# A change to a kernel

A Trainium2 kernel in Tile. Each change is traced through the code before it is run; then its result is given, and at the end why.

## The reference

~~~python
import numpy as np
import jax
import jax.numpy as jnp
def _softmax(x, axis=-1):
    return jax.nn.softmax(x, axis=axis)
def _gelu(x):
    return jax.nn.gelu(x, approximate=True)
def _silu(x):
    return jax.nn.silu(x)
def _sigmoid(x):
    return jax.nn.sigmoid(x)
def _layernorm(x, axis=-1, eps=1e-05):
    m = jnp.mean(x, axis=axis, keepdims=True)
    v = jnp.var(x, axis=axis, keepdims=True)
    return (x - m) / jnp.sqrt(v + eps)
def _scatter_add(tgt, idx, src, axis=0):
    return tgt.at[idx].add(src)
def _segment_sum(src, seg, n):
    return jax.ops.segment_sum(src, seg, n)
kernel_name = 'mk_adaln_d1_jaxref_r4_bd6188'
def setup_inputs(seed: int=0):
    np.random.seed(seed)
    _w = jnp.asarray
    def _L0_attn_setup():
        import jax, jax.numpy as jnp
        import numpy as np
        D_MODEL = 256
        N_HEADS = 16
        SEQ_LEN = 512
        BATCH = 4
        D_HEAD = D_MODEL // N_HEADS
        key = jax.random.key(seed)
        ks = jax.random.split(key, 5)
        s = 1.0 / np.sqrt(D_MODEL)
        x = jax.random.normal(ks[0], (BATCH, SEQ_LEN, D_MODEL), dtype=jnp.float32)
        W_qkv = jax.random.uniform(ks[1], (3 * D_MODEL, D_MODEL), jnp.float32, -s, s)
        b_qkv = jax.random.uniform(ks[2], (3 * D_MODEL,), jnp.float32, -s, s)
        W_o = jax.random.uniform(ks[3], (D_MODEL, D_MODEL), jnp.float32, -s, s)
        b_o = jax.random.uniform(ks[4], (D_MODEL,), jnp.float32, -s, s)
        return {'x': x, 'W_qkv': W_qkv, 'b_qkv': b_qkv, 'W_o': W_o, 'b_o': b_o}
    _L0_attn_in = _L0_attn_setup()
    def _L0_ffn_setup():
        import jax, jax.numpy as jnp
        import numpy as np
        D_MODEL, D_FF, N_EXPERTS, TOP_K = (256, 512, 8, 2)
        B, S = (2, 512)
        key = jax.random.key(seed)
        k1, k2, k3, k4 = jax.random.split(key, 4)
        scale = 0.02
        return {'x': jax.random.normal(k1, (B, S, D_MODEL), dtype=jnp.float32), 'gate_w': jax.random.normal(k2, (D_MODEL, N_EXPERTS), dtype=jnp.float32) * scale, 'w1': jax.random.normal(k3, (N_EXPERTS, D_MODEL, D_FF), dtype=jnp.float32) * scale, 'w2': jax.random.normal(k4, (N_EXPERTS, D_FF, D_MODEL), dtype=jnp.float32) * scale}
    _L0_ffn_in = _L0_ffn_setup()
    _L0_c = _w((lambda *s: np.random.randn(*s).astype(np.float32) * 0.05)(4, 256))
    _L0_wmod = _w((lambda *s: np.random.randn(*s).astype(np.float32) * 0.05)(256, 6 * 256) * 256 ** (-0.5))
    _d = {'L0_attn_x': _L0_attn_in['x'], 'L0_attn_W_qkv': _L0_attn_in['W_qkv'], 'L0_attn_b_qkv': _L0_attn_in['b_qkv'], 'L0_attn_W_o': _L0_attn_in['W_o'], 'L0_attn_b_o': _L0_attn_in['b_o'], 'L0_ffn_gate_w': _L0_ffn_in['gate_w'], 'L0_ffn_w1': _L0_ffn_in['w1'], 'L0_ffn_w2': _L0_ffn_in['w2'], 'L0_c': _L0_c, 'L0_wmod': _L0_wmod}
    _x0 = _d['L0_attn_x']
    _d['L0_attn_x'] = jax.random.normal(jax.random.fold_in(jax.random.key(seed), 1), (4, 1024, 256), dtype=_x0.dtype)
    del _x0
    return _d
def reference(L0_attn_x, L0_attn_W_qkv, L0_attn_b_qkv, L0_attn_W_o, L0_attn_b_o, L0_ffn_gate_w, L0_ffn_w1, L0_ffn_w2, L0_c, L0_wmod):
    def _L0_attn_ref(x, W_qkv, b_qkv, W_o, b_o):
        import jax, jax.numpy as jnp
        import numpy as np
        D_MODEL = 256
        N_HEADS = 16
        SEQ_LEN = 512
        BATCH = 4
        D_HEAD = D_MODEL // N_HEADS
        b, t, d = x.shape
        qkv = x @ W_qkv.T + b_qkv
        qkv = qkv.reshape(b, t, 3, N_HEADS, D_HEAD)
        Q, K, V = jnp.moveaxis(qkv, 2, 0)
        Q = Q.transpose(0, 2, 1, 3)
        K = K.transpose(0, 2, 1, 3)
        V = V.transpose(0, 2, 1, 3)
        scores = jnp.einsum('bhqd,bhkd->bhqk', Q, K) / np.sqrt(D_HEAD)
        causal = jnp.triu(jnp.full((t, t), -jnp.inf, dtype=scores.dtype), k=1)
        attn = jax.nn.softmax(scores + causal, axis=-1)
        O = jnp.einsum('bhqk,bhkd->bhqd', attn, V)
        O = O.transpose(0, 2, 1, 3).reshape(b, t, d)
        return O @ W_o.T + b_o
    def _L0_ffn_ref(x, gate_w, w1, w2):
        import jax, jax.numpy as jnp
        import numpy as np
        D_MODEL, D_FF, N_EXPERTS, TOP_K = (256, 512, 8, 2)
        B, S = (2, 512)
        router_logits = jnp.einsum('bsd,de->bse', x, gate_w)
        top_logits, top_idx = jax.lax.top_k(router_logits, TOP_K)
        top_w = jax.nn.softmax(top_logits, axis=-1)
        combine = jnp.sum(jax.nn.one_hot(top_idx, N_EXPERTS, dtype=x.dtype) * top_w[..., None], axis=-2)
        h = jax.nn.silu(jnp.einsum('bsd,edf->ebsf', x, w1))
        y = jnp.einsum('ebsf,efd->ebsd', h, w2)
        out = jnp.einsum('ebsd,bse->bsd', y, combine)
        return out
    x = L0_attn_x
    mod = (_silu(L0_c) @ L0_wmod).reshape(L0_c.shape[0], 6, 1, -1)
    sa, ca, ga, sb, cb, gb = (mod[:, 0], mod[:, 1], mod[:, 2], mod[:, 3], mod[:, 4], mod[:, 5])
    ga = (2 * (ga >= 0) - 1) * jnp.maximum(jnp.abs(ga), 0.25)
    gb = (2 * (gb >= 0) - 1) * jnp.maximum(jnp.abs(gb), 0.25)
    h = _layernorm(x, axis=-1) * (1 + ca) + sa
    x = x + ga * _L0_attn_ref(h, L0_attn_W_qkv, L0_attn_b_qkv, L0_attn_W_o, L0_attn_b_o)
    h = _layernorm(x, axis=-1) * (1 + cb) + sb
    x = x + gb * _L0_ffn_ref(h, L0_ffn_gate_w, L0_ffn_w1, L0_ffn_w2)
    return x
_drawn_inputs = setup_inputs
def setup_inputs(seed=0):
    import zlib
    import numpy as np
    out = dict(_drawn_inputs(seed))
    spreads = {}
    factors = {'L0_attn_W_qkv': 7.467,
     'L0_attn_b_qkv': 8.0,
     'L0_attn_W_o': 5.903,
     'L0_attn_b_o': 21.513,
     'L0_ffn_gate_w': 4.912,
     'L0_ffn_w1': 4.274,
     'L0_ffn_w2': 4.233,
     'L0_c': 3.062,
     'L0_wmod': 3.011}
    for name, (base, spread) in spreads.items():
        noise = np.random.default_rng([zlib.crc32(name.encode()), seed]).standard_normal(out[name].shape)
        drawn = base * np.exp(spread * noise) if base else spread * noise
        out[name] = jnp.asarray(drawn.astype(out[name].dtype))
    for name, factor in factors.items():
        out[name] = (out[name] * factor).astype(out[name].dtype)
    return out
~~~

## The kernel

This version passes the check below. Parts that the changes do not touch are left out, as marked.

~~~python
from collections import deque
from contextlib import ExitStack
import concourse.bass as bass
import concourse.tile as tile
from concourse import mybir
from concourse.masks import make_identity
from concourse._compat import with_exitstack
F32 = mybir.dt.float32
I32 = mybir.dt.int32
AF = mybir.ActivationFunctionType
ALU = mybir.AluOpType
AX = mybir.AxisListType
PSUM = bass.MemoryType.PSUM
DRAM = bass.MemoryType.DRAM
P = 128
D = 256
NDC = D // P
H = 16
DH = D // H
HW = 32
NQD = H * HW // P
E = 8
FF = 512
NFC = FF // P
BLK = 256
FW = 8
RW = D + 2
EPS = 1e-5
MASKED = -3.0e38
SCALE = 1.0 / DH**0.5
def layer_norm_stats(nc, pool, x_b, eps, tag):
    nt = x_b.shape[1]
    mv = pool.tile([P, nt, 2], F32, tag=f"mv{tag}", name=f"mv{tag}")
    for t in range(nt):
        st = pool.tile([P, 6], F32, tag=f"st{tag}", name=f"st{tag}")
        nc.vector.bn_stats(st, x_b[:, t, :])
        nc.vector.bn_aggr(mv[:, t, :], st)
    ve = pool.tile([P, nt], F32, tag=f"ve{tag}", name=f"ve{tag}")
    nc.vector.tensor_scalar(ve, mv[:, :, 1], EPS, None, ALU.add)
    rs = pool.tile([P, nt], F32, tag=f"rs{tag}", name=f"rs{tag}")
    nc.scalar.activation(rs, mv[:, :, 1], AF.Sqrt, bias=eps)
    nc.vector.reciprocal(rs, rs)
    nw = pool.tile([P, nt], F32, tag=f"nw{tag}", name=f"nw{tag}")
# ... lines 44 to 48 left out
def normalized(nc, pool, x_b, mv, rs, half, tag):
    xn = pool.tile([P, 4, D], F32, tag=f"xn{tag}", name=f"xn{tag}")
    for i in range(4):
        t = 4 * half + i
        nc.vector.tensor_scalar(
            xn[:, i, :], x_b[:, t, :], mv[:, t, 0:1], rs[:, t : t + 1], ALU.subtract, ALU.mult
        )
    return xn
def transposed(nc, ps, xn, dc, ident, out, scale, bias):
    for i in range(4):
        nc.tensor.transpose(ps[:, i * P : (i + 1) * P], xn[:, i, dc * P : (dc + 1) * P], ident)
    nc.scalar.activation(out, ps, AF.Identity, bias=bias, scale=scale)
# ... lines 61 to 78 left out
):
    nc = tc.nc
    B, T, _ = x.shape
    NT = T // P
    NH = T // 512
    NTOK = B * T
    NB = (2 * NTOK - E) // BLK + E
    JUNK = E * NTOK
    const = ctx.enter_context(tc.tile_pool(name="const", bufs=1))
    xpool = ctx.enter_context(tc.tile_pool(name="xpool", bufs=1))
    dram = ctx.enter_context(tc.tile_pool(name="dram", bufs=1, space=DRAM))
    slots = dram.tile([JUNK + BLK, RW], F32, name="slots")
    results = dram.tile([2 * NTOK, D], F32, name="results")
    def ctile(shape, name, dtype=F32):
        return const.tile(shape, dtype, tag=name, name=name)
    xs = [xpool.tile([P, NT, D], F32, tag=f"x{b}", name=f"x{b}") for b in range(B)]
    x_view = x.rearrange("b (t p) d -> b p t d", p=P)
    out_view = out.rearrange("b (t p) d -> b p t d", p=P)
    for h in range(2):
        nc.sync.dma_start(out=xs[0][:, 4 * h : 4 * h + 4, :], in_=x_view[0, :, 4 * h : 4 * h + 4, :])
    ident = ctile([P, P], "ident")
    make_identity(nc, ident)
    sel = ctile([P, 4, HW], "sel")
    nc.gpsimd.memset(sel, 0.0)
    nc.gpsimd.affine_select(
        out=sel, in_=sel, compare_op=ALU.not_equal, fill=1.0, base=-DH,
        pattern=[[-HW, 4], [0, HW]], channel_multiplier=1,
    )
    cmask, kmask = ctile([P, P], "cmask"), ctile([P, P], "kmask")
    for mask, sign in ((cmask, 1), (kmask, -1)):
        nc.gpsimd.memset(mask, 0.0)
        nc.gpsimd.affine_select(
            out=mask, in_=mask, compare_op=ALU.is_ge, fill=MASKED, base=0,
            pattern=[[-sign, P]], channel_multiplier=sign,
        )
    lower, upto = ctile([P, E, E], "lower"), ctile([P, E, E], "upto")
    for mask, op in ((lower, ALU.is_gt), (upto, ALU.is_ge)):
        nc.gpsimd.memset(mask, 1.0)
        nc.gpsimd.affine_select(
            out=mask, in_=mask, compare_op=op, fill=0.0, base=0,
            pattern=[[1, E], [-1, E]], channel_multiplier=0,
        )
    before, ones = ctile([P, P], "before"), ctile([P, P], "ones")
# ... lines 122 to 125 left out
        pattern=[[1, P]], channel_multiplier=-1,
    )
    def counted(pattern, name, base=0, channel=0):
        shape = [P, *(n for _, n in pattern)]
        i = ctile(shape, name + "_i", I32)
        nc.gpsimd.iota(i, pattern=pattern, base=base, channel_multiplier=channel)
        f = ctile(shape, name)
        nc.gpsimd.tensor_copy(f, i)
        return i, f
# ... lines 135 to 139 left out
    cumt = ctile([P, NT + 1, E], "cumt")
    nc.gpsimd.memset(cumt, 0.0)
    eps = ctile([P, 1], "eps")
    nc.gpsimd.memset(eps, EPS)
    negmax = [ctile([P, 4, P], f"negmax{i}") for i in range(NH)]
    for t in negmax:
        nc.gpsimd.memset(t, 0.0)
    gates = ctile([P, B, 2, D], "gates")
    mods2 = ctile([P, B, 2, D], "mods2")
    top_w = ctile([P, B, 2, NT], "top_w")
    modT = ctile([P, 12, B], "modT")
    scale1 = ctile([P, 2, B], "scale1")
    gw = ctile([P, NDC, E], "gw")
    with tc.tile_pool(name="setup", bufs=1) as sp, tc.tile_pool(name="setup2", bufs=2) as sp2, tc.tile_pool(
        name="setup_ps", bufs=2, space=PSUM
    ) as sps:
        sc = sp.tile([P, NDC, B], F32, name="sc")
        nc.scalar.dma_start(out=sc, in_=cT.rearrange("(c p) b -> p c b", p=P))
        wm = sp.tile([P, NDC, 6 * D], F32, name="wm")
        nc.scalar.dma_start(out=wm, in_=wmod.rearrange("(c p) n -> p c n", p=P))
        nc.scalar.activation(sc, sc, AF.Silu)
        ps_m = sps.tile([P, 12, B], F32, name="ps_m")
        for n in range(12):
            for dc in range(NDC):
                nc.tensor.matmul(
                    ps_m[:, n, :], wm[:, dc, n * P : (n + 1) * P], sc[:, dc, :],
# ... lines 166 to 169 left out
        scb = sp.tile([P, NDC, B, P], F32, name="scb")
        nc.vector.tensor_copy(scb, sc.unsqueeze(3).to_broadcast([P, NDC, B, P]))
        for b in range(B):
            ps_g = sps.tile([P, 2, D], F32, name="ps_g")
# ... lines 174 to 179 left out
            g = sp2.tile([P, 2, D], F32, name="g")
            nc.scalar.copy(g, ps_g)
            sg = sp2.tile([P, 2, D], F32, name="sg")
# ... lines 183 to 186 left out
            ps_g = sps.tile([P, 2, D], F32, name="ps_g")
# ... lines 188 to 195 left out
    blank = dram.tile([P * FW, RW], F32, name="blank")
    with tc.tile_pool(name="fill", bufs=1) as fp:
        fill = fp.tile([P, FW, RW], F32, name="fill")
# ... lines 199 to 203 left out
    FILLS = list(range(0, JUNK + BLK, P * FW))
    def fill_slots(r):
        n = min(P * FW, JUNK + BLK - r)
        nc.sync.dma_start(
            out=slots[r : r + n, :].rearrange("(p j) d -> p j d", j=FW),
            in_=blank[0:n, :].rearrange("(p j) d -> p j d", j=FW),
        )
    with ExitStack() as actx:
        def pool(name, bufs, **kw):
            return actx.enter_context(tc.tile_pool(name=name, bufs=bufs, **kw))
        onp = pool("onp", 6)
        nrm = pool("nrm", 2)
        wgp = pool("wgp", 1)
        apool = pool("apool", 1)
        small = pool("small", 3)
        xnp = pool("xnp", 1)
        htp = pool("htp", 2)
        qkp = pool("qkp", 3)
        pp = pool("pp", 4)
        mdp = pool("mdp", 3)
        ps_sc = pool("ps_sc", 3, space=PSUM)
        ps_av = pool("ps_av", 1, space=PSUM)
        ps_mi = pool("ps_mi", 1, space=PSUM)
        def load(ap_in, shape, name, eng=nc.sync):
            t = apool.tile(shape, F32, tag=name, name=name)
            eng.dma_start(out=t, in_=ap_in)
            return t
        wq_s = load(wq.rearrange("(c p) n -> p c n", p=P), [P, NDC, NQD * P], "wq_s")
        wk_s = load(wk.rearrange("(c p) n -> p c n", p=P), [P, NDC, NQD * P], "wk_s")
        wv_s = load(wv.rearrange("(c p) n -> p c n", p=P), [P, NDC, D], "wv_s")
        bq_s = load(bq, [P, NQD], "bq_s", nc.scalar)
        bk_s = load(bk, [P, NQD], "bk_s", nc.scalar)
        bv_s = load(bv.partition_broadcast(P), [P, D], "bv_s", nc.scalar)
        for b in range(1, B):
            nc.sync.dma_start(out=xs[b], in_=x_view[b])
        wo_s = load(wo.rearrange("(q p) n -> p q n", p=P), [P, NQD, D], "wo_s")
        nc.sync.dma_start(out=gw, in_=gate_w.rearrange("(c p) e -> p c e", p=P))
        vaug = [apool.tile([P, NT, H, HW], F32, tag=f"vaug{i}", name=f"vaug{i}") for i in range(2)]
        for v in vaug:
            nc.gpsimd.memset(v[:, :, :, DH:HW], 1.0)
        st = {}
        def misc(early=False):
            if early:
                return ps_sc.tile([P, 2, 512], F32, tag="sc", name="ps_e")[:, 0, :]
            return ps_mi.tile([P, 512], F32, tag="mi", name="ps_mi")
        def ln_pieces(b, early=False):
            def begin():
                st["ln", b] = layer_norm_stats(nc, small, xs[b], eps, "a")
                st["hT", b] = htp.tile([P, NDC, T], F32, tag="hT", name="hT")
            def piece(half, dc):
                def run():
                    if dc == 0:
                        st["xn", b] = normalized(nc, xnp, xs[b], *st["ln", b], half, "a")
                    transposed(
                        nc, misc(early), st["xn", b], dc, ident,
                        st["hT", b][:, dc, half * 512 : (half + 1) * 512],
                        scale1[:, dc, b : b + 1], modT[:, dc, b : b + 1],
                    )
                return run
            return [begin] + [piece(h, dc) for h in range(NH) for dc in range(NDC)]
        def v_pieces(b, early=False):
            def piece(t):
                def run():
                    ps = misc(early)
                    for dc in range(NDC):
                        nc.tensor.matmul(
                            ps[:, 0:D], st["hT", b][:, dc, t * P : (t + 1) * P], wv_s[:, dc, :],
                            start=(dc == 0), stop=(dc == NDC - 1),
                        )
                    nc.vector.tensor_tensor(
                        vaug[b % 2][:, t, :, 0:DH],
                        ps[:, 0:D].rearrange("p (h d) -> p h d", d=DH),
                        bv_s.rearrange("p (h d) -> p h d", d=DH),
                        ALU.add,
                    )
                return run
            return [piece(t) for t in range(NT)]
        def qk_pieces(u, early=False):
            b, qd = divmod(u, NQD)
            def piece(which, half):
                def run():
                    if (which, u) not in st:
                        st[which, u] = qkp.tile([P, T], F32, tag=which, name=which)
                    w = wq_s if which == "qT" else wk_s
                    cols = slice(half * 512, (half + 1) * 512)
                    ps = misc(early)
                    for dc in range(NDC):
                        nc.tensor.matmul(
                            ps, w[:, dc, qd * P : (qd + 1) * P], st["hT", b][:, dc, cols],
                            start=(dc == 0), stop=(dc == NDC - 1),
                        )
                    if which == "qT":
                        nc.vector.tensor_scalar(
                            st[which, u][:, cols], ps, bq_s[:, qd : qd + 1], SCALE, ALU.add, ALU.mult
                        )
                    else:
                        nc.scalar.activation(
                            st[which, u][:, cols], ps, AF.Identity, bias=bk_s[:, qd : qd + 1], scale=1.0
                        )
                return run
            return [piece(w, half) for half in range(NH) for w in ("qT", "kT")]
        m_steps = [(qt, kb) for qt in range(NT) for kb in range(qt // 4 + 1)]
        def m_step(u, i):
            qt, kb = m_steps[i]
            last = kb == qt // 4
            n = (qt % 4 + 1) * P if last else 512
            qT, kT = st["qT", u], st["kT", u]
            for pr in range(2):
                if kb == 0:
                    md = mdp.tile([P, 2, P + 2], F32, tag=f"md{pr}", name=f"md{pr}")
                    st["md", pr] = md, 0
                md, have = st["md", pr]
                ps = ps_sc.tile([P, 2, 512], F32, tag="sc", name="ps_max")
                for jj in range(2):
                    r = HW * (2 * pr + jj)
                    nc.tensor.matmul(
                        ps[:, jj, 0:n], qT[r : r + DH, qt * P : (qt + 1) * P],
                        kT[r : r + DH, kb * 512 : kb * 512 + n], start=True, stop=True,
                    )
                free = n - P if last else n
                if free:
                    nc.vector.tensor_reduce(md[:, :, P + have], ps[:, :, 0:free], AX.X, ALU.max)
                    have += 1
                    st["md", pr] = md, have
                if last:
                    nc.vector.tensor_tensor(
                        md[:, :, 0:P], ps[:, :, free:n], cmask.unsqueeze(1).to_broadcast([P, 2, P]), ALU.add
                    )
                    r = HW * 2 * pr + DH
                    nc.vector.tensor_reduce(
                        negmax[qt // 4][:, qt % 4, r : r + HW + 1 : HW], md[:, :, 0 : P + have],
                        AX.X, ALU.max, negate=True,
                    )
        def max_rows(u, half, early=False):
            def run():
                ps = misc(early)
                for i in range(4):
                    nc.tensor.transpose(ps[:, i * P : (i + 1) * P], negmax[half][:, i, :], ident)
                q = st["qT", u][:, half * 512 : (half + 1) * 512]
                nc.vector.tensor_tensor(q, q, ps, ALU.add)
            return run
        s_steps = [(qb, kt) for qb in range(NH) for kt in range(4 * qb + 4)]
        def s_step(u, i):
            qb, kt = s_steps[i]
            r0 = max(0, kt - 4 * qb) * P
            n = 512 - r0
            qT, kT = st["qT", u], st["kT", u]
            pts = []
            for pr in range(2):
                ps = ps_sc.tile([P, 2, 512], F32, tag="sc", name="ps_s")
                for jj in range(2):
                    r = HW * (2 * pr + jj)
                    nc.tensor.matmul(
                        ps[:, jj, 0:n], kT[r : r + DH + 1, kt * P : (kt + 1) * P],
                        qT[r : r + DH + 1, qb * 512 + r0 : (qb + 1) * 512], start=True, stop=True,
                    )
                if kt >= 4 * qb:
                    nc.vector.tensor_tensor(
                        ps[:, :, 0:P], ps[:, :, 0:P], kmask.unsqueeze(1).to_broadcast([P, 2, P]), ALU.add
                    )
                pt = pp.tile([P, 2, 512], F32, tag="pt", name="pt")
                nc.scalar.activation(pt[:, :, 0:n], ps[:, :, 0:n], AF.Exp)
                pts.append(pt)
            return u, qb, kt, r0, pts
        def av_step(u, qb, kt, r0, pts):
            b, qd = divmod(u, NQD)
            if kt == 0:
                st["av"] = ps_av.tile([P, 512], F32, tag="av", name="av")
            av = st["av"]
            for j in range(4):
                nc.tensor.matmul(
                    av[HW * j : HW * (j + 1), r0:512], vaug[b % 2][:, kt, 4 * qd + j, :],
                    pts[j // 2][:, j % 2, 0 : 512 - r0], start=(kt == 0), stop=(kt == 4 * qb + 3),
                )
            if kt < 4 * qb + 3:
                return None
            ot = nrm.tile([P, 512], F32, tag="ot", name="ot")
            nc.vector.tensor_copy(ot, av)
            def run():
                if ("on", u) not in st:
                    st["on", u] = onp.tile([P, T], F32, tag="on", name="on")
                ps = misc()
                nc.tensor.matmul(ps, sel.rearrange("p j i -> p (j i)"), ot, start=True, stop=True)
                rec = nrm.tile([P, 512], F32, tag="rec", name="rec")
                nc.vector.reciprocal(rec, ps)
                nc.vector.tensor_tensor(st["on", u][:, qb * 512 : (qb + 1) * 512], ot, rec, ALU.mult)
            return run
        def gated_wo(b):
            def run():
                st["wg", b] = wgp.tile([P, NQD, D], F32, tag="wg", name="wg")
                nc.gpsimd.tensor_tensor(
                    st["wg", b], wo_s, gates[:, b, 0:1, :].to_broadcast([P, NQD, D]), ALU.mult
                )
            return run
        def wo_pieces(b):
            def piece(t):
                def run():
                    ps = misc()
                    for qd in range(NQD):
                        nc.tensor.matmul(
                            ps[:, 0:D], st["on", NQD * b + qd][:, t * P : (t + 1) * P], st["wg", b][:, qd, :],
                            start=(qd == 0), stop=(qd == NQD - 1),
                        )
                    nc.vector.tensor_tensor(xs[b][:, t, :], xs[b][:, t, :], ps[:, 0:D], ALU.add)
                return run
            return [piece(t) for t in range(NT)]
        for f in ln_pieces(0, True) + qk_pieces(0, True) + v_pieces(0, True) + qk_pieces(1, True):
            f()
        for i in range(len(m_steps)):
            m_step(0, i)
        max_rows(0, 0, True)()
        NU = B * NQD
        todo = deque([max_rows(0, 1)])
        pending = None
        def finish(av):
            run = av_step(*av)
            if run is not None:
                todo.appendleft(run)
        for u in range(NU):
            b, qd = divmod(u, NQD)
            if qd == 0 and b + 1 < B:
                todo.extend(ln_pieces(b + 1))
            if qd < 2 and b > 0:
                todo.extend(wo_pieces(b - 1)[4 * qd : 4 * qd + 4])
            if qd == 1 and b + 1 < B:
                todo.extend(v_pieces(b + 1))
            if qd == 2:
                todo.append(gated_wo(b))
            if u + 2 < NU:
                todo.extend(qk_pieces(u + 2))
            if u > 1:
                for r in FILLS[3 * (u - 2) : 3 * (u - 1)]:
                    fill_slots(r)
            for i in range(len(s_steps)):
                now = s_step(u, i)
                if u + 1 < NU:
                    m_step(u + 1, i)
                    if m_steps[i][0] == 4 and m_steps[i][1] == 0:
                        todo.appendleft(max_rows(u + 1, 0))
                if pending is not None:
                    finish(pending)
                pending = now
                for _ in range(-(-len(todo) // (len(s_steps) - i))):
                    todo.popleft()()
            if u + 1 < NU:
                todo.appendleft(max_rows(u + 1, 1))
        finish(pending)
        todo.extend(wo_pieces(B - 1))
        while todo:
            todo.popleft()()
    with ExitStack() as ectx:
        def pool(name, bufs, **kw):
            return ectx.enter_context(tc.tile_pool(name=name, bufs=bufs, **kw))
# ... lines 457 to 468 left out
        NJ = BLK // P
        st = {}
        def misc():
            return ps_x.tile([P, 512], F32, tag="x", name="ps_r")
        def route_pieces(b):
            def begin():
                st["ln2"] = layer_norm_stats(nc, rp, xs[b], eps, "b")
                st["hr"] = hrp.tile([P, NT, RW], F32, tag="hr", name="hr")
                st["lg"] = rp.tile([P, NT, E], F32, tag="lg", name="lg")
            def rows(half):
                def run():
                    mv, rs = st["ln2"]
                    for i in range(4):
                        t = 4 * half + i
                        row = st["hr"][:, t, 0:D]
                        nc.vector.scalar_tensor_tensor(
                            row, xs[b][:, t, :], mv[:, t, 0:1], mods2[:, b, 0, :], ALU.subtract, ALU.mult
                        )
                        nc.vector.scalar_tensor_tensor(
                            row, row, rs[:, t : t + 1], mods2[:, b, 1, :], ALU.mult, ALU.add
                        )
                return run
            def turned(half, dc):
                def run():
                    if dc == 0:
                        st["h2T"] = h2p.tile([P, NDC, 512], F32, tag="h2T", name="h2T")
                    ps = misc()
                    for i in range(4):
                        nc.tensor.transpose(
                            ps[:, i * P : (i + 1) * P], st["hr"][:, 4 * half + i, dc * P : (dc + 1) * P], ident
                        )
                    nc.scalar.copy(st["h2T"][:, dc, :], ps)
                return run
            def logits(half):
                def run():
                    ps = misc()
                    for i in range(4):
                        for dc in range(NDC):
                            nc.tensor.matmul(
                                ps[:, i * E : (i + 1) * E], st["h2T"][:, dc, i * P : (i + 1) * P], gw[:, dc, :],
                                start=(dc == 0), stop=(dc == NDC - 1),
                            )
                    nc.vector.tensor_copy(
                        st["lg"][:, 4 * half : 4 * half + 4, :],
                        ps[:, 0 : 4 * E].rearrange("p (i e) -> p i e", e=E),
                    )
# ... lines 515 to 519 left out
        def tmp(name, shape, dtype=F32):
            return rp.tile(shape, dtype, tag=name, name=name)
# ... lines 522 to 571 left out
        def send(b, k):
            hr = st["hr"]
            nc.vector.tensor_copy(hr[:, :, D].bitcast(I32), goes[k][:, b * NT : (b + 1) * NT])
            nc.vector.tensor_copy(hr[:, :, D + 1], top_w[:, b, k, :])
            for t in range(NT):
                sent = nc.gpsimd.indirect_dma_start(
                    out=slots, out_offset=bass.IndirectOffsetOnAxis(ap=st["slot"][:, k, t : t + 1], axis=0),
                    in_=hr[:, t, :], in_offset=None,
                ).ins
                tc.declare_no_dep(sent, group="sent", reason="no two tokens have the same slot")
                tc.add_to_no_dep_group("sent", sent)
# ... lines 583 to 585 left out
        ps = misc()[:, 0:E]
# ... lines 587 to 619 left out
        def fetch(i):
# ... lines 621 to 627 left out
            xb = xbp.tile([P, NJ, RW], F32, tag="xb", name="xb")
            nc.sync.dma_start(out=xb, in_=slots[bass.ds(r, BLK), :].rearrange("(p j) d -> p j d", j=NJ))
            wa = wp.tile([P, NDC, FF], F32, tag="wa", name="wa")
            nc.sync.dma_start(out=wa, in_=w1[bass.ds(e, 1)].rearrange("a (c p) f -> p (a c) f", p=P))
            wb = wp.tile([P, NFC, D], F32, tag="wb", name="wb")
            nc.sync.dma_start(out=wb, in_=w2[bass.ds(e, 1)].rearrange("a (c p) d -> p (a c) d", p=P))
            return xb, wa, wb
        def turned(xb):
            ps = ps_x.tile([P, NDC, BLK], F32, tag="x", name="ps_x")
            for dc in range(NDC):
                for j in range(NJ):
                    nc.tensor.transpose(ps[:, dc, j * P : (j + 1) * P], xb[:, j, dc * P : (dc + 1) * P], ident)
            xt = xtp.tile([P, NDC, BLK], F32, tag="xt", name="xt")
            nc.vector.tensor_copy(xt, ps)
            return xt
        def hidden(xt, w):
            hs = hp.tile([P, NFC, BLK], F32, tag="hs", name="hs")
            for f2 in range(NFC // 2):
                ps = ps_h.tile([P, 2, BLK], F32, tag="h", name="ps_h")
# ... lines 647 to 655 left out
        def answered(xb, hs, w):
            ps = ps_y.tile([P, NJ, D], F32, tag="y", name="ps_y")
# ... lines 658 to 663 left out
            y = yp.tile([P, NJ, D], F32, tag="y", name="y")
# ... lines 665 to 672 left out
        ready, last = None, None
# ... lines 674 to 684 left out
        def results_of(n):
            b, half = divmod(n, 2)
            y = op.tile([P, 2, 4, D], F32, tag="yy", name="yy")
            for k in range(2):
                r = k * NTOK + b * T + half * 512
                (nc.sync, nc.scalar)[k].dma_start(
                    out=y[:, k], in_=results[r : r + 512, :].rearrange("(t p) d -> p t d", p=P)
                )
            return y
# ... lines 694 to 707 left out
def kernel(**inputs):
# ... lines 709 to 712 left out
    def by_head(m):
        padded = np.zeros((H, HW, m.shape[1]), m.dtype)
        padded[:, :DH] = m.reshape(H, DH, -1)
        return padded
    w_qkv, b_qkv = a["attn_W_qkv"], a["attn_b_qkv"][:, None]
    bk = by_head(b_qkv[D : 2 * D])
    bk[:, DH] = 1.0
    wo = by_head(np.ascontiguousarray(a["attn_W_o"].T))
    wo[0, DH] = a["attn_b_o"]
# ... lines 722 to 738 left out
    for name, v in laid.items():
        v = np.ascontiguousarray(v)
        arrays[f"in_{name}_dram"] = v
        args.append(
            nc.dram_tensor(f"in_{name}_dram", v.shape, mybir.dt.from_np(v.dtype), kind="ExternalInput").ap()
        )
    args.append(nc.dram_tensor("out_0_dram", laid["x"].shape, F32, kind="ExternalOutput").ap())
# ... lines 746 to 750 left out
~~~

## The check

Each version is built for the chip and then run in the instruction-level simulator with its race detector on. The run must end, and the outputs must be finite and agree with the reference within bounds. A version can fail by a data race, a semaphore race, a deadlock, NaN or inf, wrong values, a read of memory that it has not written, or a refusal by the build. The simulator fills memory that was never written with NaN and refuses most reads of bytes that still belong to an earlier tile. Tile gives a tile its slot at its first write; tiles of one tag take their slots in the order in which the code first writes them, while other ready work may be reordered; a deadlock over slots is found when the kernel is built. The race detector takes semaphore waits and drains, with what follows from them, as order. Queue order serves between TensorE's matmuls and transposes, except in the row-tile case below; on another engine it does not order a compute instruction's write after an earlier compute instruction's read, whatever the distance. It also counts as data races, when nothing orders them, two engines on one PSUM bank and 32-partition quadrant, reads included; two matmuls from different row tiles of one tiling mode into one bank and quadrant; and two Pool instructions in which different Q7 cores both read or both write the same 16 partitions, the cores being counted from each operand's start partition. A wait on an engine's compute instruction covers its earlier compute instructions. Most reads of SBUF or PSUM bytes last written under another tensor's name are refused, padding included.

## Change 1, to the kernel above

~~~diff
--- before.py
+++ after.py
@@ -98,19 +98,25 @@
         nc.sync.dma_start(out=xs[0][:, 4 * h : 4 * h + 4, :], in_=x_view[0, :, 4 * h : 4 * h + 4, :])
     ident = ctile([P, P], "ident")
     make_identity(nc, ident)
-    sel = ctile([P, 4, HW], "sel")
-    nc.gpsimd.memset(sel, 0.0)
+    extra = ctile([P, 1], "extra")
+    nc.gpsimd.memset(extra, 0.0)
+    for j in range(4):
+        nc.gpsimd.affine_select(
+            out=extra, in_=extra, compare_op=ALU.not_equal, fill=-1.0, base=-HW * j - DH,
+            pattern=[[0, 1]], channel_multiplier=1,
+        )
+    kmask = ctile([P, P], "kmask")
+    nc.gpsimd.memset(kmask, 0.0)
     nc.gpsimd.affine_select(
-        out=sel, in_=sel, compare_op=ALU.not_equal, fill=1.0, base=-DH,
-        pattern=[[-HW, 4], [0, HW]], channel_multiplier=1,
+        out=kmask, in_=kmask, compare_op=ALU.is_ge, fill=MASKED, base=0, pattern=[[1, P]],
+        channel_multiplier=-1,
     )
-    cmask, kmask = ctile([P, P], "cmask"), ctile([P, P], "kmask")
-    for mask, sign in ((cmask, 1), (kmask, -1)):
-        nc.gpsimd.memset(mask, 0.0)
-        nc.gpsimd.affine_select(
-            out=mask, in_=mask, compare_op=ALU.is_ge, fill=MASKED, base=0,
-            pattern=[[-sign, P]], channel_multiplier=sign,
-        )
+    cmask = ctile([P, 512], "cmask")
+    nc.gpsimd.memset(cmask, 0.0)
+    nc.gpsimd.affine_select(
+        out=cmask[:, 512 - P : 512], in_=cmask[:, 512 - P : 512], compare_op=ALU.is_ge, fill=MASKED,
+        base=0, pattern=[[-1, P]], channel_multiplier=1,
+    )
     lower, upto = ctile([P, E, E], "lower"), ctile([P, E, E], "upto")
     for mask, op in ((lower, ALU.is_gt), (upto, ALU.is_ge)):
         nc.gpsimd.memset(mask, 1.0)
@@ -141,15 +147,13 @@
     nc.gpsimd.memset(cumt, 0.0)
     eps = ctile([P, 1], "eps")
     nc.gpsimd.memset(eps, EPS)
-    negmax = [ctile([P, 4, P], f"negmax{i}") for i in range(NH)]
-    for t in negmax:
-        nc.gpsimd.memset(t, 0.0)
     gates = ctile([P, B, 2, D], "gates")
     mods2 = ctile([P, B, 2, D], "mods2")
     top_w = ctile([P, B, 2, NT], "top_w")
     modT = ctile([P, 12, B], "modT")
     scale1 = ctile([P, 2, B], "scale1")
     gw = ctile([P, NDC, E], "gw")
+    wq_s, wk_s = ctile([P, NDC, D], "wq_s"), ctile([P, NDC, D], "wk_s")
     with tc.tile_pool(name="setup", bufs=1) as sp, tc.tile_pool(name="setup2", bufs=2) as sp2, tc.tile_pool(
         name="setup_ps", bufs=2, space=PSUM
     ) as sps:
@@ -157,6 +161,10 @@
         nc.scalar.dma_start(out=sc, in_=cT.rearrange("(c p) b -> p c b", p=P))
         wm = sp.tile([P, NDC, 6 * D], F32, name="wm")
         nc.scalar.dma_start(out=wm, in_=wmod.rearrange("(c p) n -> p c n", p=P))
+        for w, w_s in ((wq, wq_s), (wk, wk_s)):
+            padded = sp2.tile([P, NDC, H, HW], F32, name="padded")
+            nc.sync.dma_start(out=padded, in_=w.rearrange("(c p) (h w) -> p c h w", p=P, w=HW))
+            nc.gpsimd.tensor_copy(w_s.rearrange("p c (h d) -> p c h d", d=DH), padded[:, :, :, 0:DH])
         nc.scalar.activation(sc, sc, AF.Silu)
         ps_m = sps.tile([P, 12, B], F32, name="ps_m")
         for n in range(12):
@@ -211,36 +219,53 @@
     with ExitStack() as actx:
         def pool(name, bufs, **kw):
             return actx.enter_context(tc.tile_pool(name=name, bufs=bufs, **kw))
-        onp = pool("onp", 6)
+        apool = pool("apool", 1)
+        ocp = pool("ocp", 2)
         nrm = pool("nrm", 2)
         wgp = pool("wgp", 1)
-        apool = pool("apool", 1)
         small = pool("small", 3)
         xnp = pool("xnp", 1)
-        htp = pool("htp", 2)
-        qkp = pool("qkp", 3)
-        pp = pool("pp", 4)
-        mdp = pool("mdp", 3)
+        htp = pool("htp", 1)
+        qkc = pool("qkc", 2)
+        pp = pool("pp", 6)
+        mxp = pool("mxp", 3)
+        dnp = actx.enter_context(tc.tile_pool(name="dnp", bufs=3, space=DRAM))
         ps_sc = pool("ps_sc", 3, space=PSUM)
         ps_av = pool("ps_av", 1, space=PSUM)
         ps_mi = pool("ps_mi", 1, space=PSUM)
+        def atile(shape, name):
+            return apool.tile(shape, F32, tag=name, name=name)
         def load(ap_in, shape, name, eng=nc.sync):
-            t = apool.tile(shape, F32, tag=name, name=name)
+            t = atile(shape, name)
             eng.dma_start(out=t, in_=ap_in)
             return t
-        wq_s = load(wq.rearrange("(c p) n -> p c n", p=P), [P, NDC, NQD * P], "wq_s")
-        wk_s = load(wk.rearrange("(c p) n -> p c n", p=P), [P, NDC, NQD * P], "wk_s")
+        bq_s, bk_s = atile([P, 2], "bq_s"), atile([P, 2], "bk_s")
+        for src, dst in ((bq, bq_s), (bk, bk_s)):
+            for a in range(2):
+                for j in range(4):
+                    r = 64 * a + DH * j
+                    nc.scalar.dma_start(out=dst[r : r + DH, :], in_=src[HW * j : HW * j + DH, a : NQD : 2])
         wv_s = load(wv.rearrange("(c p) n -> p c n", p=P), [P, NDC, D], "wv_s")
-        bq_s = load(bq, [P, NQD], "bq_s", nc.scalar)
-        bk_s = load(bk, [P, NQD], "bk_s", nc.scalar)
         bv_s = load(bv.partition_broadcast(P), [P, D], "bv_s", nc.scalar)
         for b in range(1, B):
             nc.sync.dma_start(out=xs[b], in_=x_view[b])
-        wo_s = load(wo.rearrange("(q p) n -> p q n", p=P), [P, NQD, D], "wo_s")
+        wo_s = atile([P, 2, D], "wo_s")
+        for h in range(H):
+            r = DH * (h % 8)
+            nc.sync.dma_start(out=wo_s[r : r + DH, h // 8, :], in_=wo[HW * h : HW * h + DH, :])
+        bo_s = load(wo[DH : DH + 1, :].to_broadcast([P, D]), [P, D], "bo_s")
         nc.sync.dma_start(out=gw, in_=gate_w.rearrange("(c p) e -> p c e", p=P))
-        vaug = [apool.tile([P, NT, H, HW], F32, tag=f"vaug{i}", name=f"vaug{i}") for i in range(2)]
+        vaug = [atile([P, NT, H, HW], f"vaug{i}") for i in range(2)]
         for v in vaug:
             nc.gpsimd.memset(v[:, :, :, DH:HW], 1.0)
+        qTs = [atile([P, T], f"qT{i}") for i in range(3)]
+        kTs = [atile([P, T], f"kT{i}") for i in range(3)]
+        for i in range(3):
+            nc.gpsimd.memset(qTs[i], 0.0)
+            nc.scalar.copy(kTs[i], extra.to_broadcast([P, T]))
+        unused = atile([P, 512], "unused")
+        zrows = dnp.tile([4, T], F32, tag="zrows", name="zrows")
+        nc.sync.dma_start(out=zrows, in_=qTs[0][0:4, :])
         st = {}
         def misc(early=False):
             if early:
@@ -278,95 +303,98 @@
                     )
                 return run
             return [piece(t) for t in range(NT)]
-        def qk_pieces(u, early=False):
-            b, qd = divmod(u, NQD)
+        def qk_pieces(b, c, early=False):
             def piece(which, half):
                 def run():
-                    if (which, u) not in st:
-                        st[which, u] = qkp.tile([P, T], F32, tag=which, name=which)
-                    w = wq_s if which == "qT" else wk_s
+                    if half == 0:
+                        st[which, b, c] = qkc.tile([P, T], F32, tag=which, name=which)
+                    w = wq_s if which == "qc" else wk_s
                     cols = slice(half * 512, (half + 1) * 512)
                     ps = misc(early)
                     for dc in range(NDC):
                         nc.tensor.matmul(
-                            ps, w[:, dc, qd * P : (qd + 1) * P], st["hT", b][:, dc, cols],
+                            ps, w[:, dc, c * P : (c + 1) * P], st["hT", b][:, dc, cols],
                             start=(dc == 0), stop=(dc == NDC - 1),
                         )
-                    if which == "qT":
+                    if which == "qc":
                         nc.vector.tensor_scalar(
-                            st[which, u][:, cols], ps, bq_s[:, qd : qd + 1], SCALE, ALU.add, ALU.mult
+                            st[which, b, c][:, cols], ps, bq_s[:, c : c + 1], SCALE, ALU.add, ALU.mult
                         )
                     else:
                         nc.scalar.activation(
-                            st[which, u][:, cols], ps, AF.Identity, bias=bk_s[:, qd : qd + 1], scale=1.0
+                            st[which, b, c][:, cols], ps, AF.Identity, bias=bk_s[:, c : c + 1], scale=1.0
                         )
                 return run
-            return [piece(w, half) for half in range(NH) for w in ("qT", "kT")]
+            return [piece(w, half) for half in range(NH) for w in ("qc", "kc")]
+        def spread(u):
+            def run():
+                b, qd = divmod(u, NQD)
+                nc.sync.dma_start(out=qTs[u % 3][DH : P : HW, :], in_=zrows)
+                for src, dst in ((st["qc", b, qd // 2], qTs[u % 3]), (st["kc", b, qd // 2], kTs[u % 3])):
+                    for j in range(4):
+                        r = 64 * (qd % 2) + DH * j
+                        nc.sync.dma_start(out=dst[HW * j : HW * j + DH, :], in_=src[r : r + DH, :])
+            return run
         m_steps = [(qt, kb) for qt in range(NT) for kb in range(qt // 4 + 1)]
-        def m_step(u, i):
+        def m_step(u, i, pr):
             qt, kb = m_steps[i]
-            last = kb == qt // 4
+            half = qt // 4
+            last = kb == half
             n = (qt % 4 + 1) * P if last else 512
-            qT, kT = st["qT", u], st["kT", u]
-            for pr in range(2):
-                if kb == 0:
-                    md = mdp.tile([P, 2, P + 2], F32, tag=f"md{pr}", name=f"md{pr}")
-                    st["md", pr] = md, 0
-                md, have = st["md", pr]
-                ps = ps_sc.tile([P, 2, 512], F32, tag="sc", name="ps_max")
-                for jj in range(2):
-                    r = HW * (2 * pr + jj)
-                    nc.tensor.matmul(
-                        ps[:, jj, 0:n], qT[r : r + DH, qt * P : (qt + 1) * P],
-                        kT[r : r + DH, kb * 512 : kb * 512 + n], start=True, stop=True,
-                    )
-                free = n - P if last else n
-                if free:
-                    nc.vector.tensor_reduce(md[:, :, P + have], ps[:, :, 0:free], AX.X, ALU.max)
-                    have += 1
-                    st["md", pr] = md, have
-                if last:
-                    nc.vector.tensor_tensor(
-                        md[:, :, 0:P], ps[:, :, free:n], cmask.unsqueeze(1).to_broadcast([P, 2, P]), ALU.add
-                    )
-                    r = HW * 2 * pr + DH
-                    nc.vector.tensor_reduce(
-                        negmax[qt // 4][:, qt % 4, r : r + HW + 1 : HW], md[:, :, 0 : P + have],
-                        AX.X, ALU.max, negate=True,
-                    )
+            qT, kT = qTs[u % 3], kTs[u % 3]
+            ps = ps_sc.tile([P, 2, 512], F32, tag="sc", name="ps_max")
+            for jj in range(2):
+                r = HW * (2 * pr + jj)
+                nc.tensor.matmul(
+                    ps[:, jj, 0:n], qT[r : r + HW, qt * P : (qt + 1) * P],
+                    kT[r : r + HW, kb * 512 : kb * 512 + n], start=True, stop=True,
+                )
+            if not last:
+                st["mf", pr] = mxp.tile([P, 2], F32, tag=f"mf{pr}", name=f"mf{pr}")
+                nc.vector.tensor_reduce(st["mf", pr], ps, AX.X, ALU.max)
+                return
+            if ("mx", u, half) not in st:
+                st["mx", u, half] = mxp.tile([P, 4, 4], F32, tag="mx", name="mx")
+            for jj in range(2):
+                nc.vector.tensor_tensor_reduce(
+                    out=unused[:, 0:n], in0=ps[:, jj, 0:n], in1=cmask[:, 512 - n : 512], scale=1.0,
+                    scalar=st["mf", pr][:, jj : jj + 1] if kb else MASKED, op0=ALU.add, op1=ALU.max,
+                    accum_out=st["mx", u, half][:, 2 * pr + jj, qt % 4 : qt % 4 + 1],
+                )
         def max_rows(u, half, early=False):
             def run():
-                ps = misc(early)
-                for i in range(4):
-                    nc.tensor.transpose(ps[:, i * P : (i + 1) * P], negmax[half][:, i, :], ident)
-                q = st["qT", u][:, half * 512 : (half + 1) * 512]
-                nc.vector.tensor_tensor(q, q, ps, ALU.add)
+                ps = misc(early)[0:16, 0:P]
+                nc.tensor.transpose(ps, st["mx", u, half].rearrange("p j i -> p (j i)"), ident)
+                rows = mxp.tile([16, P], F32, tag="rows", name="rows")
+                nc.scalar.copy(rows, ps)
+                nc.sync.dma_start(
+                    out=qTs[u % 3][DH : P : HW, half * 512 : (half + 1) * 512], in_=rows
+                )
             return run
         s_steps = [(qb, kt) for qb in range(NH) for kt in range(4 * qb + 4)]
-        def s_step(u, i):
+        def s_step(u, i, pr):
             qb, kt = s_steps[i]
             r0 = max(0, kt - 4 * qb) * P
             n = 512 - r0
-            qT, kT = st["qT", u], st["kT", u]
-            pts = []
-            for pr in range(2):
-                ps = ps_sc.tile([P, 2, 512], F32, tag="sc", name="ps_s")
-                for jj in range(2):
-                    r = HW * (2 * pr + jj)
-                    nc.tensor.matmul(
-                        ps[:, jj, 0:n], kT[r : r + DH + 1, kt * P : (kt + 1) * P],
-                        qT[r : r + DH + 1, qb * 512 + r0 : (qb + 1) * 512], start=True, stop=True,
-                    )
-                if kt >= 4 * qb:
-                    nc.vector.tensor_tensor(
-                        ps[:, :, 0:P], ps[:, :, 0:P], kmask.unsqueeze(1).to_broadcast([P, 2, P]), ALU.add
-                    )
-                pt = pp.tile([P, 2, 512], F32, tag="pt", name="pt")
-                nc.scalar.activation(pt[:, :, 0:n], ps[:, :, 0:n], AF.Exp)
-                pts.append(pt)
-            return u, qb, kt, r0, pts
-        def av_step(u, qb, kt, r0, pts):
+            qT, kT = qTs[u % 3], kTs[u % 3]
+            ps = ps_sc.tile([P, 2, 512], F32, tag="sc", name="ps_s")
+            for jj in range(2):
+                r = HW * (2 * pr + jj)
+                nc.tensor.matmul(
+                    ps[:, jj, 0:n], kT[r : r + HW, kt * P : (kt + 1) * P],
+                    qT[r : r + HW, qb * 512 + r0 : (qb + 1) * 512], start=True, stop=True,
+                )
+            if kt >= 4 * qb:
+                nc.vector.tensor_tensor(
+                    ps[:, :, 0:P], ps[:, :, 0:P], kmask.unsqueeze(1).to_broadcast([P, 2, P]), ALU.add
+                )
+            pt = pp.tile([P, 2, 512], F32, tag="pt", name="pt")
+            nc.scalar.activation(pt[:, :, 0:n], ps[:, :, 0:n], AF.Exp)
+            return pt
+        def av_step(u, i, pts):
             b, qd = divmod(u, NQD)
+            qb, kt = s_steps[i]
+            r0 = max(0, kt - 4 * qb) * P
             if kt == 0:
                 st["av"] = ps_av.tile([P, 512], F32, tag="av", name="av")
             av = st["av"]
@@ -376,78 +404,114 @@
                     pts[j // 2][:, j % 2, 0 : 512 - r0], start=(kt == 0), stop=(kt == 4 * qb + 3),
                 )
             if kt < 4 * qb + 3:
-                return None
+                return []
+            cols = slice(qb * 512, (qb + 1) * 512)
             ot = nrm.tile([P, 512], F32, tag="ot", name="ot")
-            nc.vector.tensor_copy(ot, av)
-            def run():
-                if ("on", u) not in st:
-                    st["on", u] = onp.tile([P, T], F32, tag="on", name="on")
-                ps = misc()
-                nc.tensor.matmul(ps, sel.rearrange("p j i -> p (j i)"), ot, start=True, stop=True)
+            nc.scalar.copy(ot, av)
+            if ("oc", b) not in st:
+                st["oc", b] = ocp.tile([P, 2, T], F32, tag="oc", name="oc")
+            oc = st["oc", b][:, qd // 2, :]
+            at = 64 * (qd % 2)
+            sums = nrm.tile([P, 16], F32, tag="sums", name="sums")
+            nc.sync.dma_start(out=sums, in_=ot[DH : P : HW, :])
+            for j in range(4):
+                r = at + DH * j
+                nc.sync.dma_start(out=oc[r : r + DH, cols], in_=ot[HW * j : HW * j + DH, :])
+            def invert():
+                nc.vector.reciprocal(sums, sums)
+                inv = dnp.tile([4, 512], F32, tag="inv", name="inv")
+                nc.sync.dma_start(out=inv.rearrange("j (c i) -> (j c) i", i=16), in_=sums)
                 rec = nrm.tile([P, 512], F32, tag="rec", name="rec")
-                nc.vector.reciprocal(rec, ps)
-                nc.vector.tensor_tensor(st["on", u][:, qb * 512 : (qb + 1) * 512], ot, rec, ALU.mult)
-            return run
+                nc.sync.dma_start(
+                    out=rec[at : at + 64, :], in_=inv.unsqueeze(1).to_broadcast([4, DH, 512])
+                )
+                st["rec", u, qb] = rec
+            def divide():
+                rec = st.pop(("rec", u, qb))
+                nc.gpsimd.tensor_tensor(
+                    oc[at : at + 64, cols], oc[at : at + 64, cols], rec[at : at + 64, :], ALU.mult
+                )
+            return [invert, divide]
         def gated_wo(b):
             def run():
-                st["wg", b] = wgp.tile([P, NQD, D], F32, tag="wg", name="wg")
+                st["wg", b] = wgp.tile([P, 2, D], F32, tag="wg", name="wg")
                 nc.gpsimd.tensor_tensor(
-                    st["wg", b], wo_s, gates[:, b, 0:1, :].to_broadcast([P, NQD, D]), ALU.mult
-                )
+                    st["wg", b], wo_s, gates[:, b, 0:1, :].to_broadcast([P, 2, D]), ALU.mult
+                )
+                bg = wgp.tile([P, D], F32, tag="bg", name="bg")
+                nc.gpsimd.tensor_tensor(bg, bo_s, gates[:, b, 0, :], ALU.mult)
+                for t in range(NT):
+                    nc.gpsimd.tensor_tensor(xs[b][:, t, :], xs[b][:, t, :], bg, ALU.add)
             return run
         def wo_pieces(b):
             def piece(t):
                 def run():
                     ps = misc()
-                    for qd in range(NQD):
+                    for c in range(2):
                         nc.tensor.matmul(
-                            ps[:, 0:D], st["on", NQD * b + qd][:, t * P : (t + 1) * P], st["wg", b][:, qd, :],
-                            start=(qd == 0), stop=(qd == NQD - 1),
+                            ps[:, 0:D], st["oc", b][:, c, t * P : (t + 1) * P], st["wg", b][:, c, :],
+                            start=(c == 0), stop=(c == 1),
                         )
                     nc.vector.tensor_tensor(xs[b][:, t, :], xs[b][:, t, :], ps[:, 0:D], ALU.add)
                 return run
             return [piece(t) for t in range(NT)]
-        for f in ln_pieces(0, True) + qk_pieces(0, True) + v_pieces(0, True) + qk_pieces(1, True):
+        for f in (
+            ln_pieces(0, True) + qk_pieces(0, 0, True) + [spread(0)] + qk_pieces(0, 1, True)
+            + [spread(1)] + v_pieces(0, True)
+        ):
             f()
         for i in range(len(m_steps)):
-            m_step(0, i)
+            for pr in range(2):
+                m_step(0, i, pr)
         max_rows(0, 0, True)()
         NU = B * NQD
         todo = deque([max_rows(0, 1)])
+        soon = deque()
         pending = None
+        step = 0
         def finish(av):
-            run = av_step(*av)
-            if run is not None:
-                todo.appendleft(run)
+            for k, f in enumerate(av_step(*av)):
+                soon.append((step + 2 + 2 * k, f))
         for u in range(NU):
             b, qd = divmod(u, NQD)
+            if u + 2 < NU:
+                todo.append(spread(u + 2))
+            if qd == 1 and b > 0:
+                todo.extend(wo_pieces(b - 1))
             if qd == 0 and b + 1 < B:
                 todo.extend(ln_pieces(b + 1))
-            if qd < 2 and b > 0:
-                todo.extend(wo_pieces(b - 1)[4 * qd : 4 * qd + 4])
             if qd == 1 and b + 1 < B:
+                todo.extend(qk_pieces(b + 1, 0))
+            if qd == 2 and b + 1 < B:
                 todo.extend(v_pieces(b + 1))
+            if qd == 3 and b + 1 < B:
+                todo.extend(qk_pieces(b + 1, 1))
             if qd == 2:
                 todo.append(gated_wo(b))
-            if u + 2 < NU:
-                todo.extend(qk_pieces(u + 2))
-            if u > 1:
-                for r in FILLS[3 * (u - 2) : 3 * (u - 1)]:
-                    fill_slots(r)
+            fills = deque(FILLS[3 * (u - 2) : 3 * (u - 1)] if u > 1 else [])
             for i in range(len(s_steps)):
-                now = s_step(u, i)
-                if u + 1 < NU:
-                    m_step(u + 1, i)
-                    if m_steps[i][0] == 4 and m_steps[i][1] == 0:
-                        todo.appendleft(max_rows(u + 1, 0))
+                pts = []
+                for pr in range(2):
+                    pts.append(s_step(u, i, pr))
+                    if u + 1 < NU:
+                        m_step(u + 1, i, 1 - pr)
+                if u + 1 < NU and m_steps[i] == (4, 0):
+                    todo.appendleft(max_rows(u + 1, 0))
                 if pending is not None:
                     finish(pending)
-                pending = now
+                pending = u, i, pts
+                while soon and soon[0][0] <= step:
+                    soon.popleft()[1]()
                 for _ in range(-(-len(todo) // (len(s_steps) - i))):
                     todo.popleft()()
+                if i % 4 == 1 and fills:
+                    fill_slots(fills.popleft())
+                step += 1
             if u + 1 < NU:
                 todo.appendleft(max_rows(u + 1, 1))
         finish(pending)
+        while soon:
+            soon.popleft()[1]()
         todo.extend(wo_pieces(B - 1))
         while todo:
             todo.popleft()()
~~~

### Trace

1. Hunks in order:
   - Constants: `sel` is replaced by `extra` [P,1]. `kmask` is rebuilt and `cmask` widens to [P,512].
   - `negmax` goes, and `wq_s`, `wk_s` become constants of 256 columns.
   - Setup: DMA into `padded`, then a Pool copy that drops the padding.
   - Pools: `onp`, `qkp`, `mdp` go. `ocp`, `qkc`, `mxp` and the DRAM pool `dnp` come, `htp` is 1, `pp` is 6.
   - Loads: `bq_s`, `bk_s`, `wo_s`, `bo_s`, three persistent `qTs`/`kTs`, `unused`, `zrows`.
   - `qk_pieces` makes compact chunks, `spread` places heads on 32-row strips by DMA, `m_step` uses `tensor_tensor_reduce`, `max_rows` sends row 16 of each strip by DMA.
   - `av_step` moves outputs and sums by DMA, and `invert` and `divide` follow through `soon`. `gated_wo` adds the bias on Pool. The main loop is reordered.

2. Masks and `extra`. `cmask[:, 512 - P : 512]` keeps `p - i >= 0`, as before, and `kmask` keeps `i - p >= 0`. `extra` gets -1 where `p - 32j - 16 == 0`, and 0 elsewhere. Each `affine_select` works in place on all 128 partitions. `sel` has no printed user left. This closes.

3. Head layout. Compact column `h*16+d` puts head 4qd+j in chunk `qd // 2`, row `64*(qd%2)+16j`. `bq_s` takes `src[HW*j : HW*j+DH, a:NQD:2]`, so column c holds qd = 2c+a, which matches. `spread` reads `src[r : r + DH, :]` with that same r. `wo_s` uses `DH * (h % 8)` and `h // 8`, and `oc` uses `64 * (qd % 2) + DH * j` and `qd // 2`. For h = 7 (qd 1, j 3) every formula gives row 112, chunk 0.

4. Unwritten bytes? The strips use 32 contraction rows. Rows 17–31 of `qTs` come from the memset and those of `kTs` from `nc.scalar.copy(kTs[i], extra.to_broadcast([P, T]))`, so both are zero. Row 16 of a strip is zero in q until `max_rows`, so 0 × -1 leaves the max pass unchanged. Later it subtracts the max. `zrows` is written from a zeroed `qTs[0]` before `spread(0)`.

5. Max pass. `nc.vector.tensor_tensor_reduce` reads one PSUM operand, `ps[:, jj, 0:n]`, and SBUF `cmask`, and writes SBUF. That satisfies the one-PSUM-input limit the Trainium skill gives for VectorE. For step (4,0), n = 512 goes into `mf`. Step (4,1) takes n = 128 with `mf` as seed, and for kb 0 alone the seed is MASKED. All 16 columns of `mx` for a half are written before `max_rows`, which is queued at step (4,0) for half 0 and after the loop for half 1. Transposed row `j*4+i` lands at strip j, column `128i+p`, by flat order of 2048 elements. The sides have shapes [16,128] and [4,512]. The Trainium skill does not say the two sides of a DMA must have one shape, and its descriptor measurements include sides split differently. This stays a small doubt.

6. PSUM. `ps[:, jj, ...]` is one bank per row tile, and `pr` changes the tile. A slot goes back to another row tile only after VectorE or ScalarE has read it, which puts a wait between. The total is 6 + 1 + 1 = 8 banks. `av` keeps four column strips. This closes.

7. Rotation. Trip u = 0: `spread(2)` writes buffer 2 from chunk (0,1), made in the prologue. Trip u = 2: `spread(4)` needs (1,0), queued at u = 1. Trip u = 4: `spread(6)` needs (1,1), queued at u = 3. Buffer (u+2)%3 last served unit u-1, whose `s_step` calls are over. `qkc` chunk (1,0) replaces (0,0), whose last read was `spread(1)`. `hT` of b is done at qd 3 of block b-1, before `ln_pieces(b + 1)`. `oc` of b+2 replaces that of b after `wo_pieces(b)`. At u = 15 no spread is queued, and the tail drains `soon` before the last `wo_pieces`. Slots close without a cycle.

8. Normalisation. `sums[32j+c, i]` takes `ot[16+32j, 16c+i]`, and `inv.rearrange("j (c i) -> (j c) i")` undoes it. `rec` gets head j on rows at+16j to at+16j+15. Divisors are positive. The bias is added once per block as gate times `bo_s`, from `wo[DH]`, where `wo[0, DH]` was set. Values close.

9. Space. Persistent q/k add 24 KiB and `unused` 2, and `pp` adds 8. `onp` to `ocp` frees 8, `htp` 8, `qkp` 8, padded weights about 8 (4 return in `const`), `mdp` about 6. There is no growth worth a sum.

10. New Pool instructions. `divide` runs `nc.gpsimd.tensor_tensor(oc[at : at + 64, cols], ..., rec[at : at + 64, :], ALU.mult)`. With at = 64 its operands start at partition 64. Counted from the start partition as the check does, cores 0–3 serve 64–127. `gated_wo` works on all 128 partitions, so cores 4–7 serve 64–127 there. The Trainium skill warns that consecutive Pool instructions are no barrier between Q7 cores. Is there a wait between the two?

11. Block b, u = 4b+2. The qd 1, qb 1 `divide` (at 64) is queued near i = 4: `finish` at i = 0, `invert` two steps on, `divide` four on. The qd 2, qb 0 `divide` (at 0) comes near i = 8. `gated_wo`, at the back of `todo`, comes in the last trips for b < 3; for b = 3 `todo` is nearly empty and it comes at i = 1. It reads `wo_s`, `gates`, `bo_s`, `xs` and writes `wg`, `bg`, `xs`. None of these is written by the earlier divide, so byte tracking gives no wait on it.

12. An indirect wait? `nrm` has two slots, so the qd 2, qb 0 `rec` waits for the qd 1, qb 0 divide. That is one divide too early to cover qd 1, qb 1. On the other side, for b < 3 the qd 3, qb 0 divide (at 64) depends on a `rec` slot released by the qd 2, qb 0 divide, itself before `gated_wo`, so that release covers nothing of `gated_wo`. No wait found so far orders either neighbour at 64 with the full-width bias adds in these blocks.

13. Does it count when the bytes differ? The check names different cores that "both read or both write the same 16 partitions". Two reads could never conflict by bytes, so the rule reads as one on partitions. Partitions 64–79 are written by core 0 in `divide` and by core 4 in `gated_wo`. If the detector also asks for shared bytes, the pair would be clean, since all writers of `oc` rows 64–127 use one core mapping.

14. Weighing. Layout, values, slots and space close. The unequal DMA shapes are a minor build doubt. The half-height Pool multiply at partition 64 beside full-height Pool work, with no covering wait found, is the strongest fault and recurs in each block. The forecast is a data race between Pool instructions, with the reading of step 13 as the main uncertainty.

Verdict before the run: it fails with a data race (chance of passing: 38 in 100).

### Result

The version passed the check. It also gave the right result on a Trainium2 chip.

## Why change 1 passed

A near version produced NaN or inf:

~~~text
NonfiniteError: dt.float32@ps_s_666_set:[[1024, 128], [1, 1024]]_acted has 137 nonfinite elements, 0.104522705078125%
~~~

From that version to this one:

~~~diff
--- before.py
+++ after.py
@@ -106,4 +106,10 @@
             pattern=[[0, 1]], channel_multiplier=1,
         )
+    kmask = ctile([P, P], "kmask")
+    nc.gpsimd.memset(kmask, 0.0)
+    nc.gpsimd.affine_select(
+        out=kmask, in_=kmask, compare_op=ALU.is_ge, fill=MASKED, base=0, pattern=[[1, P]],
+        channel_multiplier=-1,
+    )
     cmask = ctile([P, 512], "cmask")
     nc.gpsimd.memset(cmask, 0.0)
@@ -260,7 +266,5 @@
         unused = atile([P, 512], "unused")
         zrows = dnp.tile([4, T], F32, tag="zrows", name="zrows")
-        zsrc = atile([4, T], "zsrc")
-        nc.gpsimd.memset(zsrc, 0.0)
-        nc.sync.dma_start(out=zrows, in_=zsrc)
+        nc.sync.dma_start(out=zrows, in_=qTs[0][0:4, :])
         st = {}
         def misc(early=False):
@@ -381,11 +385,10 @@
                     qT[r : r + HW, qb * 512 + r0 : (qb + 1) * 512], start=True, stop=True,
                 )
+            if kt >= 4 * qb:
+                nc.vector.tensor_tensor(
+                    ps[:, :, 0:P], ps[:, :, 0:P], kmask.unsqueeze(1).to_broadcast([P, 2, P]), ALU.add
+                )
             pt = pp.tile([P, 2, 512], F32, tag="pt", name="pt")
             nc.scalar.activation(pt[:, :, 0:n], ps[:, :, 0:n], AF.Exp)
-            if kt >= 4 * qb:
-                nc.gpsimd.affine_select(
-                    out=pt[:, :, 0:P], in_=pt[:, :, 0:P], compare_op=ALU.is_ge, fill=0.0, base=0,
-                    pattern=[[0, 2], [1, P]], channel_multiplier=-1,
-                )
             return pt
         def av_step(u, i, pts):
@@ -474,5 +477,5 @@
             if u + 2 < NU:
                 todo.append(spread(u + 2))
-            if qd == 0 and b > 0:
+            if qd == 1 and b > 0:
                 todo.extend(wo_pieces(b - 1))
             if qd == 0 and b + 1 < B:
@@ -484,5 +487,5 @@
             if qd == 3 and b + 1 < B:
                 todo.extend(qk_pieces(b + 1, 1))
-            if qd == 1:
+            if qd == 2:
                 todo.append(gated_wo(b))
             fills = deque(FILLS[3 * (u - 2) : 3 * (u - 1)] if u > 1 else [])
~~~

The deciding rule comes from the code. `max_rows` puts into q only the maximum over causal keys, because `m_step` adds `cmask` before `op1=ALU.max`. In a diagonal tile, the score of a future key minus that maximum therefore has no upper bound. `s_step` guards this by adding `kmask` to `ps[:, :, 0:P]` when `kt >= 4 * qb`, before `AF.Exp`. A future key then sits near -3.0e38 and its exponential is 0.

The near version omitted that add, exponentiated the unmasked scores, and zeroed the future keys afterwards with `affine_select` on `pt`. The message names the activation of `ps_s`, so the value was already nonfinite before that select. Its pattern is 128 × 1024 = 131072 elements, and 137 of them is the printed 0.1045 %. All 2 × 512 columns were active, so r0 was 0. An off-diagonal tile holds only causal keys, so the tile is likely the first diagonal one, kt = 4·qb, with exponentials that overflowed to inf. Whether the later select would have cleaned the outputs is not run.

Row 16 also has to be right: k holds -1 from `extra`, and `spread` resets q through `zrows` before the max pass.

The trace in hindsight. Steps 12 and 14 went wrong; the core count of step 10 holds. Steps 12 and 14 took `divide` at partition 64 against `gated_wo` on all 128 partitions as a certain enough conflict, with no wait between them. Step 12 also overlooked that the bias adds read `bg`, which a Pool instruction just before them writes. A wait for that write would cover the earlier `divide` too, so the bias adds need not be unordered with it; the `wg` and `bg` multiplies are not covered that way. Step 11 itself records that the two touch disjoint tiles, though the check's rule names partitions and not bytes. The skill page's warning concerns a Pool instruction reading what a different core wrote in the previous one. Step 13 saw the reading by shared bytes and set it aside, in line with the check's words. The pass shows that the pair was not flagged. Which wait orders the pair is not shown, and the pass alone does not settle the hazard for the chip.

The doubt of step 5 over a [16,128] source for a [4,512] destination did not materialise either.

No step asked whether `AF.Exp` can overflow. Step 2 checked how `kmask` is built, and step 8 closed the values without noting that the causal maximum leaves future keys unbounded until `kmask` is added.

To carry over. When a change touches a causal softmax whose row maximum covers only the allowed keys, check that the mask is added before the exponential, since zeroing afterwards comes after the overflow. Before forecasting a Pool core conflict, look for every wait between the two instructions, those between Pool instructions included.
